# A change to a kernel

A Trainium2 kernel in raw Bass. Each change is traced through the code before it is run; then its result is given, and at the end why.

## The inputs

From the reference program:

~~~python
kernel_name = 'mk_lm_tower_d1_tok_ids1024_r4_c66f20'
~~~

The reference program's inputs, by name, type and shape:

~~~text
x: int32 [8, 512]
L0_tok_weight: float32 [8000, 256]
L0_attn_W_qkv: float32 [768, 256]
L0_attn_W_o: float32 [256, 256]
L0_ffn_gate_w: float32 [8, 256]
L0_ffn_expert_w: float32 [8, 256, 256]
~~~

## The kernel

This version passes the check below. Parts that the changes do not touch are left out, as marked.

~~~python
from contextlib import ExitStack
import numpy as np
import concourse.bass as bass
from concourse import mybir
F32 = mybir.dt.float32
BF16 = mybir.dt.bfloat16
I32 = mybir.dt.int32
U32 = mybir.dt.uint32
ALU = mybir.AluOpType
ACT = mybir.ActivationFunctionType
AX = mybir.AxisListType
P = 128
HEADS = 16
HEAD_DIM = 16
PAIRS = HEAD_DIM // 2
# ... lines 16 to 18 left out
GROUP = 4
TERMS = [(0, 0), (0, 1), (0, 2), (1, 0), (1, 1), (2, 0)]
TROWS = len(TERMS) * HEAD_DIM
MROWS = 3
class Seq:
    def __init__(self, c, q=None):
        self.c, self.q = c, q
        self.index = c if q is None else 2 * q + c
        self.parity = c % 2
    def plus(self, n):
        return Seq(self.c + n, self.q)
class Signal:
    def __init__(self, sem, per, primed=0):
        self.sem, self.per, self.primed = sem, per, primed
    def due(self, s, n):
        return s.q is not None or s.c * self.per + n > 0
    def at(self, s, n):
        value = s.c * self.per + n + self.primed
        assert value > 0, "nothing to wait for, or prime it"
        return value if s.q is None else s.index * self.per + (n + self.primed)
def tower(nc, x, weight, w_qk, w_v, w_o, w_gate, w_exp, rope, ident, identb, mask, tables, out):
    B, S, _ = out.shape
    DEPTH, D = weight.shape
    C = D // P
    T = S // P
    E = w_gate.shape[2]
    G = HEADS // GROUP
# ... lines 46 to 49 left out
    RT = 8
# ... lines 51 to 59 left out
    N1, N2 = len(U1), len(U2)
# ... lines 61 to 65 left out
    YB = (2, 3)
    with ExitStack() as ctx:
        def sb(name, shape, dt=F32):
            return ctx.enter_context(nc.sbuf_tensor(name, shape, dt))
        def signal(name, per, primed=0):
            return Signal(ctx.enter_context(nc.semaphore(name)), per, primed)
        wqk = sb("wqk", [P, C, 4, P])
        wv = sb("wv", [P, C, D])
        wo = sb("wo", [P, C, D])
# ... lines 75 to 77 left out
        idf = sb("idf", [P, P])
# ... lines 79 to 81 left out
        before = sb("before", [P, 2, P], BF16)
# ... lines 83 to 91 left out
        xn = sb("xn", [P, T, D])
        xnT = sb("xnT", [P, C, S])
        turn = sb("turn", [P, 4, S])
        qk = sb("qk", [P, 2, 2, S])
        parts = sb("parts", [P, 3, 2, 2, S], BF16)
        qs = [sb(f"qs{p}", [TROWS + MROWS, HEADS, S], BF16) for p in range(2)]
        ks = [sb(f"ks{p}", [TROWS + MROWS, HEADS, S], BF16) for p in range(2)]
        VN = T * HEADS * 2 * HEAD_DIM
        vbuf = sb("vbuf", [P, max(2 * VN, RT * W)])
        vaug = [vbuf[:, p * VN:(p + 1) * VN].rearrange("p (i h d) -> p i h d", i=T, h=HEADS)
                for p in range(2)]
        negm = sb("negm", [P, 2, T, GROUP])
        mrest = sb("mrest", [P, 2, T, GROUP])
        mparts = sb("mparts", [P, 2, T, MROWS, GROUP], BF16)
# ... lines 106 to 115 stand in the diff
        xr = sb("xr", [P, T, W])
        xn2 = xr[:, :, 0:D]
# ... lines 118 to 123 left out
        tw = turn[0:1, :, 0:NT * E]
        tn = qk[0:1, 0, :, :].rearrange("p a s -> p (a s)")[:, 0:8 * NT].rearrange("p (a n) -> p a n", n=NT)
# ... lines 126 to 132 stand in the diff
        consts = signal("front_consts", 0)
        consts2 = signal("later_consts", 0)
# ... lines 135 to 144 left out
        xt_rdy = signal("xT_ready", C)
        qk_ps = signal("qk_in_psum", 4)
        v_ps = signal("v_in_psum", 2)
        v_rdy = signal("v_ready", 2)
        turned = signal("rope_products", 8)
        roped = signal("rope_sums", 4)
        high = signal("high_parts", 2)
        less = signal("rests", 2)
        middle = signal("middle_parts", 2)
        low = signal("low_parts", 2)
        stacked = signal("stacked", 16 * 4 * len(TERMS))
# ... lines 156 to 159 left out
        mt_ps = signal("maxT_in_psum", G)
        mt_rdy = signal("maxT_ready", G)
        m_in = [signal(f"max_rows_in{p}", 16 * G // 2) for p in range(2)]
        s2_ps = signal("scoresT_in_psum", A2)
        exped = signal("exp_done", A2)
# ... lines 165 to 174 stand in the diff
        xn2_rdy = signal("xn2_ready", T)
        x2_ps = signal("x2T_in_psum", C)
        x2_rdy = signal("x2T_ready", C)
        g_ps = signal("gates_in_psum", 1, 1)
# ... lines 179 to 181 left out
        r_step = signal("route_step", 6, 1)
# ... lines 183 to 191 left out
        y_ps = signal("y_in_psum", RT, 2)
        y_rdy = signal("y_ready", RT, 2)
        y_out = [signal(f"y{u}_scattered", 16) for u in range(RT)]
        waited = signal("waited", 0)
# ... lines 196 to 212 left out
            return probs[:, k % RING, 0:n * w].rearrange("p (h w) -> p h w", w=w)
        def value(sig, rd, n):
# ... lines 215 to 220 stand in the diff
        def tile_no(rd, u):
            return rd[0] * RT + u if rd[1] is None else rd[1] * RT + (rd[0] * RT + u)
        def later_tiles(engine, tile):
# ... lines 224 to 228 left out
        def misc(m):
            return MB + m % 2
        @block.sync
        def _(sp):
            sp.dma_start(ids_all[:, 0:B, :], x).then_inc(ids_in.sem, 16)
            for dst, src in ((idf, ident), (wqk, w_qk), (trig, rope), (wv, w_v)):
                sp.dma_start(dst[:], src).then_inc(consts.sem, 16)
            for dst, src in ((idb, identb), (causal, mask[0]), (rank, mask[1]),
                             (before, tables[0]), (cnt, tables[1]), (tok, tables[2]), (tab, tables[3]), (wg, w_gate)):
# ... lines 238 to 257 stand in the diff
                sp.wait_ge(rows_in.sem, rows_in.at(f, 16 * T))
                sp.dma_start(res[f.parity][:, :, :], emb[f.parity][:, :, :]).then_inc(res_in.sem, 16)
# ... lines 260 to 287 stand in the diff
                    sp.wait_ge(routed.sem, routed.at(b, 16 * T))
                    sp.sem_inc(xr_free.sem, 1)
            schedule(sp, start, body, lambda s: None)
            def load(rd, u):
                row = sp.value_load(tiles[0:1, 0, bass.ds(tile_no(rd, u), 1)], min_val=0, max_val=E * CAP)
                if rd != (0, None):
                    sp.wait_ge(y_out[u].sem, value(y_out[u], rd, 0))
                sp.dma_start(xin[:, u, :], routed_rows[bass.ds(row, P), :]).then_inc(tile_in[u].sem, 16)
            sp.wait_ge(ta_step.sem, N_TA)
# ... lines 297 to 302 stand in the diff
                    sp.dma_start(routed_rows[E * CAP:E * CAP + P, :], pad).then_inc(padded.sem, 16)
                if n == NA - 3:
                    sp.wait_ge(tb_step.sem, 2)
                    for e in range(E // 2):
                        pad_rows(sp, e)
                load((n // RT, None), n % RT)
            sp.wait_ge(routed.sem, B * routed.per)
            sp.wait_ge(padded.sem, 16 * (E + 1))
            sp.wait_ge(tb_step.sem, N_TB)
            later_tiles(sp, load)
            for u in range(RT):
                sp.wait_ge(y_out[u].sem, NT // RT * 16)
        @block.gpsimd
        def _(pool):
# ... lines 317 to 338 left out
            def rope_sum(f, t, eo):
                pool.wait_ge(turned.sem, turned.at(f, 4 * t + eo + 3))
                if t == 0:
                    if low.due(f, 0):
                        pool.wait_ge(low.sem, low.at(f, 0))
                nc.gpsimd.tensor_tensor(qk[:, t, eo, :], turn[:, 2 * eo, :], turn[:, 2 * eo + 1, :],
                                        ALU.add if eo else ALU.subtract).then_inc(roped.sem, 1)
# ... lines 346 to 361 left out
            def base_tile(k, i):
                pool.wait_ge(xn2_rdy.sem, xn2_rdy.at(k, i + 1))
                nc.gpsimd.tensor_tensor(xr[:, i, D:2 * D], h2[:, i, :], xn2[:, i, :],
                                        ALU.add).then_inc(base.sem, 1)
            def route(k, i):
                if i == 0:
                    pool.wait_ge(p_rdy.sem, p_rdy.at(k, 1))
                    pool.wait_ge(base.sem, base.at(k, T))
                    pool.sem_inc(waited.sem, 1)
                nc.gpsimd.indirect_dma_start(
                    out=routed_rows, in_=xr[:, i, :], in_offset=None,
                    out_offset=bass.IndirectOffsetOnAxis(ap=pos[:, 1, i:i + 1].bitcast(U32), axis=0),
                    bounds_check=E * CAP - 1, oob_is_err=False).then_inc(routed.sem, 16)
            def start(s):
                f, n = s.plus(1), s.plus(2)
                for m in (f, n):
# ... lines 378 to 386 stand in the diff
                    mask_unit(s, t // N2, t % N2)
                    if not last:
# ... lines 389 to 392 left out
                            gather(n, t - 1)
                        if t in (6, 7):
# ... lines 395 to 416 stand in the diff
                nc.gpsimd.indirect_dma_start(
                    out=out_rows, in_=y[:, u, :], in_offset=None,
                    out_offset=bass.IndirectOffsetOnAxis(ap=xin[:, u, 2 * D:2 * D + 1].bitcast(U32), axis=0),
                    bounds_check=B * S - 1, oob_is_err=False).then_inc(y_out[u].sem, 16)
# ... lines 421 to 434 left out
        def _(act):
            def copy(dst, src, done):
                nc.scalar.activation(dst, src, ACT.Copy).then_inc(done.sem, 1)
            def xT(n, c):
# ... lines 439 to 452 stand in the diff
                    act.wait_ge(stacked.sem, stacked.at(f, 0))
                copy(parts[:, 0, t, :, :], qk[:, t, :, :], high)
            def middle_part(f, t):
                act.wait_ge(less.sem, less.at(f, t + 1))
                copy(parts[:, 1, t, :, :], qk[:, t, :, :], middle)
            def max_row(s, g, bank):
                act.wait_ge(mt_ps.sem, mt_ps.at(s, g + 1))
                used = m_in[g % 2]
                if used.due(s, 16 * (g // 2)):
                    act.wait_ge(used.sem, used.at(s, 16 * (g // 2)))
                copy(mrow[:, g % 2, :], ps[0:MROWS * GROUP, bank, 0:S // 2].bitcast(BF16), mt_rdy)
            def exp_unit(s, g, k):
# ... lines 465 to 469 left out
                if pv_done.due(s, last_use):
                    act.wait_ge(pv_done.sem, pv_done.at(s, last_use))
                nc.scalar.activation(probs[:, n % RING, 0:w], ps[:, S2B + n % 2, 0:w], ACT.Exp,
# ... lines 473 to 492 stand in the diff
                xT(f, 1)
                act.wait_ge(s_init.sem, N_INIT)
                for t in range(2):
# ... lines 496 to 501 stand in the diff
                xT(n, 0)
                xT(n, 1)
            def body(s, first, last):
                f, n = s.plus(1), s.plus(2)
                for t in range(A2):
                    g, k = t // N2, t % N2
                    exp_unit(s, g, k)
                    if k == 3 and not (first and g == 0):
                        out_T(s if g else s.plus(-1), (g - 1) % G)
                    if k == 5 and g < G - 1:
                        max_row(s, g + 1, misc((2, 8, 13)[g]))
                    if not last:
                        if t == 8:
# ... lines 515 to 535 stand in the diff
                copy(xinT[:, u % 2, :, :].rearrange("p c n -> p (c n)"), ps[:, u % 2, 0:D], xi_rdy)
            def tiles_T(a, b):
                for n in range(a, b):
                    tile_T((n // RT, None), n % RT)
            def end(s):
# ... lines 541 to 551 stand in the diff
                act.wait_ge(tb_step.sem, 2)
                for x_ in range(E // 2):
                    pad_rows(act, E // 2 + x_)
                    tiles_T(13 + x_, 14 + x_)
# ... lines 556 to 559 left out
        def _(dve):
            for p in range(2):
                nc.vector.memset(vaug[p], 1.0).then_inc(s_init.sem, 1)
            for sig in (n_step[1], r_step, h2_rdy, y_rdy):
                dve.sem_inc(sig.sem, sig.primed)
# ... lines 565 to 612 left out
            def products(f, t, x_):
                dve.wait_ge(qk_ps.sem, qk_ps.at(f, 2 * t + x_ + 1))
                if roped.due(f, 2 * t):
                    dve.wait_ge(roped.sem, roped.at(f, 2 * t))
                for eo in range(2):
                    nc.vector.tensor_tensor(turn[:, 2 * eo + x_, :], ps[:, misc(4 * t + x_), :],
                                            trig[:, (eo + x_) % 2, :], ALU.mult).then_inc(turned.sem, 1)
# ... lines 620 to 627 left out
            def split_max(s, g):
                dve.wait_ge(s1_max.sem, s1_max.at(s, (g + 1) * N1))
# ... lines 630 to 634 left out
                nc.vector.tensor_tensor(r, m, q[:, :, 0, :], ALU.subtract).then_inc(m_step.sem, 1)
                dve.wait_ge(m_step.sem, m_step.at(s, 3 * g + 2))
# ... lines 637 to 657 stand in the diff
                dve.wait_ge(res_in.sem, res_in.at(k, 16))
# ... lines 659 to 665 stand in the diff
            def choose(s):
                k = s.plus(-1)
                dve.wait_ge(g_ps.sem, g_ps.at(k, 1))
                sc = ps[:, misc(18), 0:T * E].rearrange("p (i e) -> p i e", e=E)
# ... lines 670 to 683 left out
            def positions(s):
# ... lines 685 to 689 left out
                bank = misc(18)
# ... lines 691 to 697 left out
                nc.vector.tensor_tensor(slot[:, 1, :, :], slot[:, 0, :, :], onehot[:, :, :], ALU.mult)\
                    .then_inc(r_step.sem, 1)
                dve.wait_ge(r_step.sem, r_step.at(k, 5))
                nc.vector.tensor_reduce(pos[:, 0, :], slot[:, 1, :, :], AX.X, ALU.add).then_inc(r_step.sem, 1)
                dve.wait_ge(r_step.sem, r_step.at(k, 6))
# ... lines 703 to 706 left out
            def start(s):
                f, n = s.plus(1), s.plus(2)
                for piece in range(11):
                    front_norm(f, piece)
                dve.wait_ge(consts.sem, 16 * N_CONST)
# ... lines 712 to 717 stand in the diff
                                            ALU.subtract).then_inc(less.sem, 1)
                for t in range(2):
                    dve.wait_ge(middle.sem, middle.at(f, t + 1))
                    nc.vector.tensor_tensor(parts[:, 2, t, :, :], qk[:, t, :, :], parts[:, 1, t, :, :],
                                            ALU.subtract).then_inc(low.sem, 1)
                dve.wait_ge(consts2.sem, 16 * N_CONST2)
# ... lines 724 to 729 left out
            def body(s, first, last):
                f, b, n = s.plus(1), s.plus(-1), s.plus(2)
                for t in range(A1):
                    if not last or t + LEAD < A1:
                        maximum(*ahead(s, t))
                    if t % N1 == 3 and not (last and t // N1 == G - 1):
                        split_max(*ahead(s, t)[0:2])
# ... lines 737 to 761 stand in the diff
            starts = cut(0, E)
            fills = cut(E, 32)
# ... lines 764 to 835 left out
            def tile_sum(rd, u):
                dve.wait_ge(y_ps.sem, value(y_ps, rd, u + 1))
                nc.vector.tensor_tensor(y[:, u, :], ps[:, YB[u % 2], 0:D], xin[:, u, D:2 * D],
                                        ALU.add).then_inc(y_rdy.sem, 1)
            def tile_sums(a, b):
                for n in range(a, b):
                    tile_sum((n // RT, None), n % RT)
# ... lines 843 to 849 stand in the diff
                residual(e, 1)
                for piece in range(11):
                    back_norm(s, piece)
                    if piece in (1, 3, 5, 7, 8, 9):
# ... lines 854 to 862 left out
                tile_sums(14, NA)
            schedule(dve, start, body, end)
# ... lines 865 to 871 stand in the diff
                for i in range(T):
                    mm = pe.transpose(ps[:, bank, i * P:(i + 1) * P], src[:, i, c * P:(c + 1) * P], idf[:, :])
                mm.then_inc(done.sem, 1)
            def turn_xn(n, c):
                pe.wait_ge(xn_rdy.sem, xn_rdy.at(n, T))
                turn_rows(xn, misc(23 + 2 * c), c, xt_ps)
            def project_qk(f, n, c):
                mm = pe.matmul(ps[:, misc((0, 1, 4, 5)[n]), :], wqk[:, c, n, :], xnT[:, c, :],
                               start=(c == 0), stop=(c == C - 1))
                if c == C - 1:
                    mm.then_inc(qk_ps.sem, 1)
            def tokens_by(src, w, bank, tile, done):
                for c in range(C):
                    mm = pe.matmul(ps[:, bank, tile % 2 * D:(tile % 2 + 1) * D], src[:, c, tile * P:(tile + 1) * P],
                                   w[:, c, :], start=(c == 0), stop=(c == C - 1))
                if tile % 2:
                    mm.then_inc(done.sem, 1)
            def turn_max(s, g, bank):
                pe.wait_ge(m_rdy.sem, m_rdy.at(s, g + 1))
                view = ps[0:MROWS * GROUP, bank, 0:S // 2].bitcast(BF16)
                for i in range(T):
# ... lines 893 to 903 stand in the diff
                w = (i + 1) * P
                bank = S1B + at % 3
                if at == 0:
                    pe.wait_ge(stacked.sem, stacked.at(s, stacked.per))
# ... lines 908 to 911 left out
                for x_ in range(n):
# ... lines 913 to 915 left out
                    mm = pe.matmul(ps[:, bank, (x_ + 1) * w - P:(x_ + 1) * w], idb[:, :],
                                   causal[:, :], start=False, stop=True)
                mm.then_inc(s1_ps.sem, 1)
            def pass2_unit(s, g, k):
# ... lines 920 to 926 left out
                for x_ in range(n):
                    hd = g * GROUP + h0 + x_
                    mm = pe.matmul(ps[:, S2B + at % 2, x_ * w:(x_ + 1) * w],
# ... lines 930 to 932 left out
            def pv(s, g, j):
# ... lines 934 to 939 left out
                for k in units:
                    _, h0, nh = U2[k]
                    pr = p_unit(g * N2 + k, U2[k])
                    for x_ in range(nh):
                        hh = h0 + x_
                        mm = pe.matmul(ps[32 * hh:32 * hh + 32, PVB, j * P:S],
                                       vaug[s.parity][:, j, g * GROUP + hh, :], pr[:, x_, :],
                                       start=(j == 0), stop=(j == T - 1))
                    mm.then_inc(pv_done.sem, 1)
            def gates(s):
                k = s.plus(-1)
# ... lines 951 to 957 stand in the diff
                pe.wait_ge(g_step.sem, g_step.at(s.plus(-1), g_step.per))
                for i in range(T + 1):
                    for j in range(min(i + 1, T)):
                        mm = pe.matmul(ps[:, misc(18), (T + i) * E:(T + i + 1) * E],
                                       before[:, 0 if i == j else 1, :], onehot[:, j, :],
                                       start=(j == 0), stop=(j == min(i, T - 1)))
                mm.then_inc(r_ps.sem, 1)
# ... lines 965 to 967 left out
            def start(s):
# ... lines 969 to 972 left out
                pe.wait_ge(xt_rdy.sem, xt_rdy.at(f, C))
# ... lines 974 to 977 left out
                pe.wait_ge(turned.sem, turned.at(f, 2))
                for c in range(C):
                    project_qk(f, 2, c)
                pe.wait_ge(turned.sem, turned.at(f, 4))
                for c in range(C):
                    project_qk(f, 3, c)
                pe.wait_ge(turned.sem, turned.at(f, 6))
# ... lines 985 to 992 stand in the diff
                    pass1_unit(*ahead(s, t))
                    if t == A1 - 5:
                        pe.wait_ge(v_rdy.sem, v_rdy.at(f, 2))
                        turn_max(f, 0, misc(19))
                pe.wait_ge(mt_rdy.sem, mt_rdy.at(f, 1))
                turn_xn(n, 0)
                pe.wait_ge(xt_rdy.sem, xt_rdy.at(n, 1))
                turn_xn(n, 1)
            def body(s, first, last):
                f, b, n = s.plus(1), s.plus(-1), s.plus(2)
                for t in range(A2):
# ... lines 1004 to 1013 left out
                    if t == 0 and not last:
                        if first:
                            pe.wait_ge(v_rdy.sem, v_rdy.at(s, 1))
                        else:
                            pe.wait_ge(r_step.sem, r_step.at(b, 0))
                        pe.wait_ge(xt_rdy.sem, xt_rdy.at(f, 1))
                        project_qk(f, 0, 0)
                    if t == 1 and not last:
                        pe.wait_ge(xt_rdy.sem, xt_rdy.at(f, 2))
                        project_qk(f, 0, 1)
                    if t in (2, 4) and not last:
                        project_qk(f, 1, t // 4)
                    if t == 5:
                        if not last:
                            pe.wait_ge(turned.sem, turned.at(f, 2))
# ... lines 1029 to 1130 stand in the diff
                pe.wait_ge(tile_in[u].sem, value(tile_in[u], rd, 16))
                pe.wait_ge(xi_rdy.sem, value(xi_rdy, rd, u - 1))
                for c in range(C):
                    mm = pe.transpose(ps[:, u % 2, c * P:(c + 1) * P], xin[:, u, c * P:(c + 1) * P], idf[:, :])
                mm.then_inc(xi_ps.sem, 1)
            def expert_tile(rd, u):
# ... lines 1137 to 1139 left out
                for c in range(C):
                    mm = pe.matmul(ps[:, YB[u % 2], 0:D], xinT[:, u % 2, c, :],
                                   we[:, c, bass.ds(e, 1), :].rearrange("p a d -> p (a d)"),
                                   start=(c == 0), stop=(c == C - 1))
                mm.then_inc(y_ps.sem, 1)
# ... lines 1145 to 1148 left out
                    expert_tile((n // RT, None), n % RT)
            def end(s):
# ... lines 1151 to 1169 stand in the diff
                    turn_rows(xn2, misc(16 + c), c, x2_ps)
                expert_tiles(8, 9)
# ... lines 1172 to 1184 left out
def kernel(x, L0_tok_weight, L0_attn_W_qkv, L0_attn_W_o, L0_ffn_gate_w, L0_ffn_expert_w):
# ... lines 1186 to 1188 left out
    D = L0_tok_weight.shape[1]
    B, S = x.shape
    E = L0_ffn_gate_w.shape[0]
    C = D // P
# ... lines 1193 to 1207 left out
    before = np.stack([np.triu(np.ones((P, P)), 1), np.ones((P, P))], axis=1).astype(ml_dtypes.bfloat16)
# ... lines 1209 to 1230 left out
~~~

## The check

Each version is built for the chip and then run in the instruction-level simulator with its race detector on. The run must end, and the outputs must be finite and agree with the reference within bounds. A version can fail by a data race, a semaphore race, a deadlock, NaN or inf, wrong values, a read of memory that it has not written, or a refusal by the build. The simulator fills memory that was never written with NaN and refuses most reads of bytes that still belong to an earlier tile. The race detector takes semaphore waits and drains, with what follows from them, as order. Queue order serves between TensorE's matmuls and transposes, except in the row-tile case below; on another engine it does not order a compute instruction's write after an earlier compute instruction's read, whatever the distance. It also counts as data races, when nothing orders them, two engines on one PSUM bank and 32-partition quadrant, reads included; two matmuls from different row tiles of one tiling mode into one bank and quadrant; and two Pool instructions in which different Q7 cores both read or both write the same 16 partitions, the cores being counted from each operand's start partition. A wait on an engine's compute instruction covers its earlier compute instructions. Most reads of SBUF or PSUM bytes last written under another tensor's name are refused, padding included.

## Change 1, to the kernel above

~~~diff
--- before.py
+++ after.py
@@ -106,10 +106,9 @@
         mrow = sb("mrow", [MROWS * GROUP, 2, S], BF16)
         probs = sb("probs", [P, RING, 512])
         oT = sb("oT", [P, 2, S])
-        rden = sb("rden", [P, 2, T * GROUP])
-        attn = sb("attn", [P, T, D])
+        araw = sb("araw", [P, 2, S])
         res = [sb(f"res{p}", [P, T, D]) for p in range(2)]
-        bT = sb("bT", [P, C, S])
+        aT = sb("aT", [P, C, S])
         h2 = sb("h2", [P, T, D])
         gate = sb("gate", [P, 2, T, E])
         gmax = sb("gmax", [P, 2, T])
@@ -126,7 +125,7 @@
         pad = probs[:, 0:2, :].rearrange("p a s -> p (a s)")[:, 0:W]
         y = probs[:, 4:8, :].rearrange("p a (b d) -> p (a b) d", d=D)
         xin = vbuf[:, 0:RT * W].rearrange("p (u w) -> p u w", w=W)
-        xinT = xnT.rearrange("p c s -> p (c s)")[:, 0:2 * D].rearrange("p (u c n) -> p u c n", u=2, c=C)
+        xinT = xn.rearrange("p i d -> p (i d)")[:, 0:2 * D].rearrange("p (u c n) -> p u c n", u=2, c=C)
         ps = ctx.enter_context(nc.psum_tensor("ps", [P, 8, 512], F32))
         NORM_STEPS = 2 * T + 2 + 3 * 3
         ids_in = signal("ids_in", 0)
@@ -165,10 +164,8 @@
         masked = signal("probs_masked", A2)
         pv_done = signal("pv_done", A2)
         ot_rdy = signal("oT_ready", G)
-        o_ps = signal("o_in_psum", G)
-        rd_rdy = signal("denominators", G)
-        at_rdy = signal("attn_ready", G)
-        aT_ps = signal("attnT_in_psum", C, 1)
+        o_in = [signal(f"outputs_moved{p}", 16 * G) for p in range(2)]
+        rd_rdy = signal("denominators_inverted", C)
         aT_rdy = signal("attnT_ready", C)
         wo_ps = signal("proj_in_psum", 2)
         h2_rdy = signal("h2_ready", 2, 1)
@@ -215,6 +212,16 @@
             c, r = rd
             base_value = c * sig.per + n + sig.primed
             return base_value if r is None else r * sig.per + base_value
+        def stack(engine, f, part, t):
+            part_rdy = (high, middle, low)[part]
+            engine.wait_ge(part_rdy.sem, part_rdy.at(f, t + 1))
+            dst = (qs, ks)[t][f.parity]
+            for n, term in enumerate(TERMS):
+                if term[t] == part:
+                    for eo in range(2):
+                        r = n * HEAD_DIM + eo * PAIRS
+                        engine.dma_start(dst[r:r + PAIRS, :, :], parts[:, part, t, eo, :])\
+                            .then_inc(stacked.sem, 16)
         def pad_rows(engine, e):
             row = engine.value_load(cnt_i[0:1, e:e + 1], min_val=e * CAP, max_val=(e + 1) * CAP - P)
             engine.dma_start(routed_rows[bass.ds(row, P), :], pad).then_inc(padded.sem, 16)
@@ -238,20 +245,19 @@
                 sp.dma_start(dst[:], src).then_inc(consts2.sem, 16)
             for p in range(2):
                 sp.dma_start(ks[p][TROWS:TROWS + MROWS, :, :], tables[4]).then_inc(consts2.sem, 16)
-            def stack(f, part, t):
-                part_rdy = (high, middle, low)[part]
-                sp.wait_ge(part_rdy.sem, part_rdy.at(f, t + 1))
-                dst = (qs, ks)[t][f.parity]
-                for n, term in enumerate(TERMS):
-                    if term[t] == part:
-                        for eo in range(2):
-                            r = n * HEAD_DIM + eo * PAIRS
-                            sp.dma_start(dst[r:r + PAIRS, :, :], parts[:, part, t, eo, :])\
-                                .then_inc(stacked.sem, 16)
             def max_rows(s, g):
                 sp.wait_ge(mt_rdy.sem, mt_rdy.at(s, g + 1))
                 sp.dma_start(qs[s.parity][TROWS:TROWS + MROWS, g * GROUP:(g + 1) * GROUP, :],
                              mrow[:, g % 2, :]).then_inc(m_in[g % 2].sem, 16)
+            def move_out(s, g):
+                sp.wait_ge(ot_rdy.sem, ot_rdy.at(s, g + 1))
+                used = g // 2
+                if aT_rdy.due(s, used):
+                    sp.sem_inc(waited.sem, 1)
+                    sp.wait_ge(aT_rdy.sem, aT_rdy.at(s, used))
+                half = slice(g % 2 * (P // 2), (g % 2 + 1) * (P // 2))
+                for x_ in range(2):
+                    sp.dma_start(araw[half, x_, :], oT[x_:P:2, g % 2, :]).then_inc(o_in[g % 2].sem, 16)
             def keep_residual(f, s):
                 if h2_rdy.due(s, 0):
                     sp.wait_ge(h2_rdy.sem, h2_rdy.at(s, 0))
@@ -260,28 +266,32 @@
             def start(s):
                 f = s.plus(1)
                 keep_residual(f, s)
+                sp.dma_start(wo[:], w_o).then_inc(consts2.sem, 16)
                 for part in range(3):
-                    stack(f, part, 0)
-                    stack(f, part, 1)
-                sp.dma_start(wo[:], w_o).then_inc(consts2.sem, 16)
+                    stack(sp, f, part, 0)
                 max_rows(f, 0)
                 sp.dma_start(we[:], w_exp).then_inc(experts_in.sem, 16)
             def body(s, first, last):
                 f, b = s.plus(1), s.plus(-1)
+                if not first:
+                    move_out(b, G - 1)
                 max_rows(s, 1)
                 if not last:
                     if s2_ps.due(s, 0):
                         sp.wait_ge(s2_ps.sem, s2_ps.at(s, 0))
-                    stack(f, 0, 0)
-                    stack(f, 1, 0)
+                    stack(sp, f, 0, 0)
+                    stack(sp, f, 1, 0)
+                move_out(s, 0)
                 max_rows(s, 2)
                 if not last:
-                    stack(f, 0, 1)
-                    stack(f, 2, 0)
-                    stack(f, 1, 1)
-                    stack(f, 2, 1)
+                    stack(sp, f, 0, 1)
+                    stack(sp, f, 2, 0)
+                    stack(sp, f, 1, 1)
+                    stack(sp, f, 2, 1)
                     keep_residual(f, s)
+                move_out(s, 1)
                 max_rows(s, 3)
+                move_out(s, 2)
                 if not last:
                     max_rows(f, 0)
                 if not first:
@@ -297,6 +307,7 @@
             sp.wait_ge(pv_done.sem, (B - 1) * pv_done.per)
             for n in range(NA):
                 if n == VN // W:
+                    move_out(Seq(B - 1), G - 1)
                     sp.wait_ge(pv_done.sem, B * pv_done.per)
                 if n == RT:
                     sp.wait_ge(tb_step.sem, 1)
@@ -378,9 +389,6 @@
                     gather_start(m)
                     for i in range(T):
                         gather(m, i)
-                for t in range(2):
-                    for eo in range(2):
-                        rope_sum(f, t, eo)
             def body(s, first, last):
                 f, b, n = s.plus(1), s.plus(-1), s.plus(2)
                 for t in range(A2):
@@ -395,22 +403,19 @@
                             rope_sum(f, 0, t - 6)
                         if t == 9:
                             rest(f, 0)
-                        if t in (13, 14):
-                            rope_sum(f, 1, t - 13)
-                        if t == 15:
+                        if t in (12, 13):
+                            rope_sum(f, 1, t - 12)
+                        if t == 14:
                             low_part(f, 0)
-                        if t == 17:
+                        if t == 16:
                             rest(f, 1)
-                        if t == 20:
+                        if t == 19:
                             low_part(f, 1)
                     if not first:
-                        if 33 <= t < 33 + T:
-                            base_tile(b, t - 33)
-                        if t in (41, 42):
-                            route(b, t - 41)
-                        if t == 43:
-                            route(b, 2)
-                            route(b, 3)
+                        if 30 <= t < 30 + T:
+                            base_tile(b, t - 30)
+                        if 37 <= t < 37 + T:
+                            route(b, t - 37)
             def scatter(rd, u):
                 pool.wait_ge(y_rdy.sem, value(y_rdy, rd, u + 1))
                 pool.sem_inc(waited.sem, 1)
@@ -439,14 +444,16 @@
                 act.wait_ge(xt_ps.sem, xt_ps.at(n, c + 1))
                 if v_ps.due(n, 0):
                     act.wait_ge(v_ps.sem, v_ps.at(n, 0))
+                if n.c > 1 and g_ps.due(n.plus(-3), 1):
+                    act.wait_ge(g_ps.sem, g_ps.at(n.plus(-3), 1))
                 copy(xnT[:, c, :], ps[:, misc(23 + 2 * c), :], xt_rdy)
             def v_half(s, k):
                 f = s.plus(1)
                 act.wait_ge(v_ps.sem, v_ps.at(f, k + 1))
                 if pv_done.due(s, 0):
                     act.wait_ge(pv_done.sem, pv_done.at(s, 0))
-                copy(vaug[f.parity][:, 2 * k:2 * k + 2, :, 0:HEAD_DIM],
-                     ps[:, misc(12 + 3 * k), :].rearrange("p (i h d) -> p i h d", i=2, d=HEAD_DIM), v_rdy)
+                copy(vaug[f.parity][:, 2 * k:2 * k + 2, :, :].rearrange("p i h (d a) -> p i h d a", a=2)[:, :, :, :, 0],
+                     ps[:, misc(12 - k), :].rearrange("p (i h d) -> p i h d", i=2, d=HEAD_DIM), v_rdy)
             def high_part(f, t):
                 act.wait_ge(roped.sem, roped.at(f, 2 * t + 2))
                 if stacked.due(f, 0):
@@ -473,20 +480,16 @@
                                      scale=HEAD_DIM ** -0.5).then_inc(exped.sem, 1)
             def out_T(s, g):
                 act.wait_ge(pv_done.sem, pv_done.at(s, (g + 1) * N2))
-                if o_ps.due(s, g - 1):
-                    act.wait_ge(o_ps.sem, o_ps.at(s, g - 1))
+                moved = o_in[g % 2]
+                if moved.due(s, 32 * (g // 2)):
+                    act.wait_ge(moved.sem, moved.at(s, 32 * (g // 2)))
                 copy(oT[:, g % 2, :], ps[:, PVB, :], ot_rdy)
-            def attn_T(s, c):
-                k = s.plus(-1)
-                act.wait_ge(aT_ps.sem, aT_ps.at(k, c + 1))
-                if g_ps.due(k, 0):
-                    act.wait_ge(g_ps.sem, g_ps.at(k, 0))
-                copy(bT[:, c, :], ps[:, misc(6 + c), :], aT_rdy)
             def x2_T(s, c):
                 k = s.plus(-1)
                 act.wait_ge(x2_ps.sem, x2_ps.at(k, c + 1))
-                act.wait_ge(wo_ps.sem, wo_ps.at(k, 2))
-                copy(bT[:, c, :], ps[:, misc(16 + c), :], x2_rdy)
+                if s.c < B - 1:
+                    act.wait_ge(v_ps.sem, v_ps.at(s.plus(1), 2))
+                copy(xnT[:, c, :], ps[:, misc(16 + c), :], x2_rdy)
             def start(s):
                 f, n = s.plus(1), s.plus(2)
                 xT(f, 0)
@@ -496,6 +499,8 @@
                     high_part(f, t)
                 for t in range(2):
                     middle_part(f, t)
+                for part in range(3):
+                    stack(act, f, part, 1)
                 v_half(s, 0)
                 v_half(s, 1)
                 max_row(f, 0, misc(19))
@@ -515,21 +520,19 @@
                             high_part(f, 0)
                         if t == 11:
                             middle_part(f, 0)
-                        if t == 16:
+                        if t == 14:
                             high_part(f, 1)
-                        if t == 19:
+                        if t == 18:
                             middle_part(f, 1)
-                        if t in (26, 31):
-                            v_half(s, t // 31)
+                        if t in (23, 25):
+                            v_half(s, t // 25)
                         if t == 38:
                             max_row(f, 0, misc(19))
-                        if t in (42, 43):
-                            xT(n, t - 42)
+                        if t in (41, 42):
+                            xT(n, t - 41)
                     if not first:
-                        if t in (13, 15):
-                            attn_T(s, t // 15)
-                        if t in (34, 35):
-                            x2_T(s, t - 34)
+                        if t in (29, 31):
+                            x2_T(s, t // 31)
             def tile_T(rd, u):
                 act.wait_ge(xi_ps.sem, value(xi_ps, rd, u + 1))
                 act.wait_ge(y_ps.sem, value(y_ps, rd, u - 1))
@@ -541,11 +544,7 @@
                 e = s.plus(1)
                 act.sem_inc(xi_rdy.sem, xi_rdy.primed)
                 out_T(s, G - 1)
-                tiles_T(0, 1)
-                attn_T(e, 0)
-                attn_T(e, 1)
-                tiles_T(1, 3)
-                tiles_T(3, 9)
+                tiles_T(0, 9)
                 x2_T(e, 0)
                 x2_T(e, 1)
                 tiles_T(9, 13)
@@ -637,21 +636,15 @@
                 nc.vector.tensor_copy(q[:, :, 1, :], r).then_inc(m_step.sem, 1)
                 dve.wait_ge(m_step.sem, m_step.at(s, 3 * g + 3))
                 nc.vector.tensor_tensor(q[:, :, 2, :], r, q[:, :, 1, :], ALU.subtract).then_inc(m_rdy.sem, 1)
-            def divide(s, g, bank):
-                dve.wait_ge(o_ps.sem, o_ps.at(s, g + 1))
-                o = ps[:, bank, :].rearrange("p (n d) -> p n d", d=2 * HEAD_DIM)
-                r = rden[:, g % 2, :]
-                nc.vector.reciprocal(r, o[:, :, HEAD_DIM]).then_inc(rd_rdy.sem, 1)
-                dve.wait_ge(rd_rdy.sem, rd_rdy.at(s, g + 1))
-                if g == 0:
-                    if aT_ps.due(s, 0):
-                        dve.wait_ge(aT_ps.sem, aT_ps.at(s, 0))
-                w = GROUP * HEAD_DIM
-                nc.vector.tensor_tensor(
-                    attn[:, :, g * w:(g + 1) * w].rearrange("p i (h d) -> p i h d", d=HEAD_DIM),
-                    ps[:, bank, :].rearrange("p (i h d) -> p i h d", i=T, d=2 * HEAD_DIM)[:, :, :, 0:HEAD_DIM],
-                    r.rearrange("p (i h a) -> p i h a", i=T, a=1).to_broadcast([P, T, GROUP, HEAD_DIM]),
-                    ALU.mult).then_inc(at_rdy.sem, 1)
+            def divide(s, c):
+                for moved in o_in:
+                    dve.wait_ge(moved.sem, moved.at(s, 32 * (c + 1)))
+                if c == 0 and wo_ps.due(s, 0):
+                    dve.wait_ge(wo_ps.sem, wo_ps.at(s, 0))
+                nc.vector.reciprocal(araw[:, 1, :], araw[:, 1, :]).then_inc(rd_rdy.sem, 1)
+                dve.wait_ge(rd_rdy.sem, rd_rdy.at(s, c + 1))
+                nc.vector.tensor_tensor(aT[:, c, :], araw[:, 0, :], araw[:, 1, :], ALU.mult)\
+                    .then_inc(aT_rdy.sem, 1)
             def residual(s, half):
                 k = s.plus(-1)
                 dve.wait_ge(wo_ps.sem, wo_ps.at(k, half + 1))
@@ -659,7 +652,7 @@
                 if base.due(k, 0):
                     dve.wait_ge(base.sem, base.at(k, 0))
                 nc.vector.tensor_tensor(h2[:, 2 * half:2 * half + 2, :], res[k.parity][:, 2 * half:2 * half + 2, :],
-                                        ps[:, misc(10 + half), :].rearrange("p (i d) -> p i d", i=2),
+                                        ps[:, misc(6 + half), :].rearrange("p (i d) -> p i d", i=2),
                                         ALU.add).then_inc(h2_rdy.sem, 1)
             def over(v):
                 return v.unsqueeze(2).to_broadcast([P, T, E])
@@ -712,6 +705,10 @@
                 for t in range(2):
                     products(f, t, 0)
                     products(f, t, 1)
+                    for eo in range(2):
+                        dve.wait_ge(turned.sem, turned.at(f, 4 * t + eo + 3))
+                        nc.vector.tensor_tensor(qk[:, t, eo, :], turn[:, 2 * eo, :], turn[:, 2 * eo + 1, :],
+                                                ALU.add if eo else ALU.subtract).then_inc(roped.sem, 1)
                 for t in range(2):
                     dve.wait_ge(high.sem, high.at(f, t + 1))
                     nc.vector.tensor_tensor(qk[:, t, :, :], qk[:, t, :, :], parts[:, 0, t, :, :],
@@ -737,25 +734,25 @@
                     if not last:
                         if t in (1, 4):
                             products(f, 0, t // 4)
-                        if t in (9, 12):
-                            products(f, 1, t // 12)
-                        for piece in {16: (0,), 17: (1,), 18: (2, 3), 20: (4, 5), 22: (6, 7), 23: (8,),
-                                      33: (9,), 34: (10,)}.get(t, ()):
+                        if t in (8, 11):
+                            products(f, 1, t // 11)
+                        for piece in {10: (0,), 12: (1,), 13: (2, 3), 17: (4, 5), 18: (6, 7), 32: (8,), 33: (9,),
+                                      35: (10,)}.get(t, ()):
                             front_norm(n, piece)
                     if not first:
                         if t == 7:
-                            divide(b, G - 1, misc(3))
-                        if t in (20, 23):
-                            residual(s, t // 23)
-                        for piece in {21: (0,), 22: (1,), 24: (2, 3), 26: (4, 5), 27: (6, 7), 28: (8,), 30: (9,),
-                                      31: (10,)}.get(t, ()):
+                            divide(b, 1)
+                        if t in (14, 19):
+                            residual(s, t // 19)
+                        for piece in {15: (0,), 16: (1,), 20: (2,), 21: (3,), 22: (4, 5), 23: (6, 7), 24: (8,),
+                                      26: (9,), 27: (10,)}.get(t, ()):
                             back_norm(b, piece)
-                        if t == 37:
+                        if t == 34:
                             choose(s)
-                        if t == 39:
+                        if t == 36:
                             positions(s)
-                    if t in (18, 29, 40):
-                        divide(s, t // N1 - 1, misc((9, 14, 21)[t // N1 - 1]))
+                    if t == 29:
+                        divide(s, 0)
             k = [0]
             def cut(at, n):
                 return tab[:, at:at + n]
@@ -843,7 +840,7 @@
             def end(s):
                 e = s.plus(1)
                 first_tiles()
-                divide(s, G - 1, misc(3))
+                divide(s, 1)
                 make_pad()
                 tile_sums(0, 2)
                 residual(e, 0)
@@ -865,7 +862,7 @@
             later_tiles(dve, tile_sum)
         @block.tensor
         def _(pe):
-            for sig in (aT_ps, g_ps, y_ps):
+            for sig in (g_ps, y_ps):
                 pe.sem_inc(sig.sem, sig.primed)
             pe.wait_ge(consts.sem, 16 * N_CONST)
             def turn_rows(src, bank, c, done):
@@ -893,11 +890,6 @@
                     mm = pe.transpose(view[:, i * P:(i + 1) * P],
                                       mparts[:, g % 2, i, :, :].rearrange("p a h -> p (a h)"), idb[:, :])
                 mm.then_inc(mt_ps.sem, 1)
-            def turn_out(s, g, bank):
-                pe.wait_ge(ot_rdy.sem, ot_rdy.at(s, g + 1))
-                for i in range(T):
-                    mm = pe.transpose(ps[:, bank, i * P:(i + 1) * P], oT[:, g % 2, i * P:(i + 1) * P], idf[:, :])
-                mm.then_inc(o_ps.sem, 1)
             def pass1_unit(s, g, k):
                 i, h0, n = U1[k]
                 at = g * N1 + k
@@ -951,7 +943,7 @@
                 pe.wait_ge(x2_rdy.sem, x2_rdy.at(k, C))
                 for i in range(T):
                     for c in range(C):
-                        mm = pe.matmul(ps[:, misc(18), i * E:(i + 1) * E], bT[:, c, i * P:(i + 1) * P],
+                        mm = pe.matmul(ps[:, misc(18), i * E:(i + 1) * E], xnT[:, c, i * P:(i + 1) * P],
                                        wg[:, c, :], start=(c == 0), stop=(c == C - 1))
                 mm.then_inc(g_ps.sem, 1)
             def ranks(s):
@@ -985,8 +977,8 @@
                 tokens_by(xnT, wv, misc(12), 0, v_ps)
                 tokens_by(xnT, wv, misc(12), 1, v_ps)
                 pe.wait_ge(turned.sem, turned.at(f, 8))
-                tokens_by(xnT, wv, misc(15), 2, v_ps)
-                tokens_by(xnT, wv, misc(15), 3, v_ps)
+                tokens_by(xnT, wv, misc(11), 2, v_ps)
+                tokens_by(xnT, wv, misc(11), 3, v_ps)
                 pe.wait_ge(s_init.sem, N_INIT)
                 pe.wait_ge(consts2.sem, 16 * N_CONST2)
                 for t in range(A1 - LEAD, A1):
@@ -1029,102 +1021,70 @@
                         else:
                             pe.wait_ge(r_step.sem, r_step.at(b, 0))
                         turn_max(s, 1, misc(2))
-                    if t == 7 and not first:
-                        if not last:
-                            pe.wait_ge(turned.sem, turned.at(f, 4))
+                    if t in (7, 8) and not last:
+                        pe.wait_ge(mt_rdy.sem, mt_rdy.at(s, 2))
+                        project_qk(f, 2, t - 7)
+                    if t in (9, 11) and not last:
+                        pe.wait_ge(turned.sem, turned.at(f, 4))
+                        project_qk(f, 3, t // 11)
+                    if t in (13, 14) and not first:
+                        pe.wait_ge(aT_rdy.sem, aT_rdy.at(b, C))
+                        if last:
+                            pe.wait_ge(mt_rdy.sem, mt_rdy.at(s, 2))
                         else:
-                            pe.wait_ge(xt_rdy.sem, xt_rdy.at(f, 2))
-                        turn_out(b, G - 1, misc(3))
-                    if t in (8, 9) and not last:
-                        pe.wait_ge(mt_rdy.sem, mt_rdy.at(s, 2))
-                        project_qk(f, 2, t - 8)
-                    if t in (11, 12) and not last:
-                        if first:
-                            pe.wait_ge(turned.sem, turned.at(f, 4))
-                        else:
-                            pe.wait_ge(at_rdy.sem, at_rdy.at(b, G))
-                        project_qk(f, 3, t - 11)
-                    if t == 13 and not first:
-                        pe.wait_ge(at_rdy.sem, at_rdy.at(b, G))
-                        if not last:
                             pe.wait_ge(turned.sem, turned.at(f, 6))
-                        else:
-                            pe.wait_ge(mt_rdy.sem, mt_rdy.at(s, 2))
-                        turn_rows(attn, misc(6), 0, aT_ps)
-                    if t == 15 and not first:
-                        if not last:
-                            pe.wait_ge(turned.sem, turned.at(f, 8))
-                        turn_rows(attn, misc(7), 1, aT_ps)
+                        tokens_by(aT, wo, misc(6), t - 13, wo_ps)
                     if t == 16:
                         if first:
                             pe.wait_ge(turned.sem, turned.at(f, 6))
                         else:
-                            pe.wait_ge(aT_rdy.sem, aT_rdy.at(b, 1))
+                            pe.wait_ge(h2_rdy.sem, h2_rdy.at(b, 1))
                         turn_max(s, 2, misc(8))
-                    if t == 18:
+                    if t in (18, 19) and not first:
+                        if last:
+                            pe.wait_ge(xt_rdy.sem, xt_rdy.at(f, 2))
+                        else:
+                            pe.wait_ge(turned.sem, turned.at(f, 8))
+                        tokens_by(aT, wo, misc(7), t - 16, wo_ps)
+                    if t in (22, 23) and not last:
+                        pe.wait_ge(mt_rdy.sem, mt_rdy.at(s, 3))
+                        tokens_by(xnT, wv, misc(12), t - 22, v_ps)
+                    if t in (24, 25) and not last:
                         if first:
                             pe.wait_ge(turned.sem, turned.at(f, 8))
                         else:
-                            pe.wait_ge(aT_rdy.sem, aT_rdy.at(b, 2))
-                        turn_out(s, 0, misc(9))
-                    if t in (19, 20) and not first:
-                        pe.wait_ge(aT_rdy.sem, aT_rdy.at(b, C))
-                        pe.wait_ge(mt_rdy.sem, mt_rdy.at(s, 3))
-                        tokens_by(bT, wo, misc(10), t - 19, wo_ps)
-                    if t in (22, 23) and not first:
-                        pe.wait_ge(at_rdy.sem, at_rdy.at(s, 1))
-                        tokens_by(bT, wo, misc(11), t - 20, wo_ps)
-                    if t in (25, 26) and not last:
-                        if first:
+                            pe.wait_ge(h2_rdy.sem, h2_rdy.at(b, 2))
+                        tokens_by(xnT, wv, misc(11), t - 22, v_ps)
+                    if t == 27:
+                        if last:
+                            pe.wait_ge(h2_rdy.sem, h2_rdy.at(b, 2))
+                        else:
+                            pe.wait_ge(v_rdy.sem, v_rdy.at(f, 2))
+                        turn_max(s, 3, misc(13))
+                    if t == 29 and not first:
+                        pe.wait_ge(xn2_rdy.sem, xn2_rdy.at(b, T))
+                        if last:
                             pe.wait_ge(mt_rdy.sem, mt_rdy.at(s, 3))
                         else:
-                            pe.wait_ge(h2_rdy.sem, h2_rdy.at(b, 1))
-                        tokens_by(xnT, wv, misc(12), t - 25, v_ps)
-                    if t == 27:
-                        if first:
-                            pe.wait_ge(at_rdy.sem, at_rdy.at(s, 1))
-                        else:
-                            pe.wait_ge(h2_rdy.sem, h2_rdy.at(b, 2))
-                        turn_max(s, 3, misc(13))
-                    if t == 29:
-                        if last:
-                            pe.wait_ge(h2_rdy.sem, h2_rdy.at(b, 1))
-                        else:
                             pe.wait_ge(v_rdy.sem, v_rdy.at(f, 1))
-                        turn_out(s, 1, misc(14))
-                    if t in (30, 31) and not last:
+                        turn_rows(xn2, misc(16), 0, x2_ps)
+                    if t == 31 and not first:
                         pe.wait_ge(mt_rdy.sem, mt_rdy.at(s, 4))
-                        tokens_by(xnT, wv, misc(15), t - 28, v_ps)
-                    if t == 34 and not first:
-                        pe.wait_ge(xn2_rdy.sem, xn2_rdy.at(b, T))
-                        pe.wait_ge(at_rdy.sem, at_rdy.at(s, 2))
-                        turn_rows(xn2, misc(16), 0, x2_ps)
-                    if t == 35 and not first:
-                        if last:
-                            pe.wait_ge(mt_rdy.sem, mt_rdy.at(s, 4))
-                        else:
-                            pe.wait_ge(v_rdy.sem, v_rdy.at(f, 2))
                         turn_rows(xn2, misc(17), 1, x2_ps)
-                    if t == 37 and not first:
+                    if t == 33 and not first:
                         gates(s)
+                    if t == 36 and not first:
+                        ranks(s)
                     if t == 38 and not last:
                         if first:
-                            pe.wait_ge(v_rdy.sem, v_rdy.at(f, 2))
+                            pe.wait_ge(mt_rdy.sem, mt_rdy.at(s, 4))
                         else:
                             pe.wait_ge(x2_rdy.sem, x2_rdy.at(b, 2))
                         turn_max(f, 0, misc(19))
-                    if t == 39 and not first:
-                        ranks(s)
-                    if t == 40:
-                        if not last:
-                            pe.wait_ge(mt_rdy.sem, mt_rdy.at(f, 1))
-                        else:
-                            pe.wait_ge(x2_rdy.sem, x2_rdy.at(b, 2))
-                        turn_out(s, 2, misc(21))
+                    if t == 41 and not last:
+                        pe.wait_ge(mt_rdy.sem, mt_rdy.at(f, 1))
+                        turn_xn(n, 0)
                     if t == 42 and not last:
-                        pe.wait_ge(at_rdy.sem, at_rdy.at(s, 3))
-                        turn_xn(n, 0)
-                    if t == 43 and not last:
                         pe.wait_ge(xt_rdy.sem, xt_rdy.at(n, 1))
                         turn_xn(n, 1)
             def turn_tile(rd, u):
@@ -1151,19 +1111,14 @@
                 e = s.plus(1)
                 pv(s, G - 1, 2)
                 pv(s, G - 1, 3)
-                pe.wait_ge(at_rdy.sem, at_rdy.at(s, 3))
-                turn_out(s, G - 1, misc(3))
                 pe.wait_ge(ta_step.sem, N_TA)
                 pe.wait_ge(experts_in.sem, 16)
                 turn_tile((0, None), 0)
-                pe.wait_ge(at_rdy.sem, at_rdy.at(s, G))
-                pe.wait_ge(r_step.sem, r_step.at(s, 0))
-                turn_rows(attn, misc(6), 0, aT_ps)
-                turn_rows(attn, misc(7), 1, aT_ps)
                 expert_tiles(0, 2)
                 pe.wait_ge(aT_rdy.sem, aT_rdy.at(s, C))
+                pe.wait_ge(r_step.sem, r_step.at(s, 0))
                 for tile in range(T):
-                    tokens_by(bT, wo, misc(10 + tile // 2), tile, wo_ps)
+                    tokens_by(aT, wo, misc(6 + tile // 2), tile, wo_ps)
                 expert_tiles(2, 8)
                 pe.wait_ge(xn2_rdy.sem, xn2_rdy.at(s, T))
                 for c in range(C):
~~~

### Trace

1. Hunks in order.
 - Buffers: `rden`, `attn` and `bT` go; `araw` [P,2,S] and `aT` [P,C,S] come. `xinT` becomes a view of `xn`.
 - Signals: `o_ps`, `at_rdy` and `aT_ps` go; `o_in[p]` has per 64, `rd_rdy` has per 2.
 - `stack` takes an engine. SP gains `move_out`, and the first ks stacking goes to ACT.
 - Pool: the start-up rope sums leave for DVE; body slots move.
 - ACT: `xT` gains a `g_ps` wait, `v_half` writes even columns, `out_T` waits on `o_in`, `x2_T` writes `xnT`.
 - DVE: `divide` works on `araw`, `residual` reads misc(6)/(7), slots move.
 - PE: `turn_out` and the attn transposes go, `gates` reads `xnT`, and misc banks are dealt anew.

2. Layout. Do values and ones land right? `vaug` is memset to 1.0, and `v_half` writes index 0 of each pair, so of a head's 32 columns the even ones are values and the odd ones are ones. pv puts head hh at PSUM partitions 32hh..32hh+31. `oT[x_:P:2, ...]` has 64 partitions: x_=0 values, x_=1 denominators. Head hh, dim d lands on araw partition 64*(g%2)+16hh+d, with c = g//2. This is channel 64g+16hh+d, which `wo[:, c]` expects. The step of two partitions is in dim 0, and a DMA does it; the compute operands on `araw` step one row.

3. `o_in` counts. Two DMAs of 16 per group make 32, and two groups per parity make 64. `divide(s,0)` waits for 64s+32 on both, `divide(s,1)` for 64s+64. Can a later DMA fill an earlier count? `move_out(s,2)` waits `aT_rdy.at(s,1)` = 2s+1, after `divide(s,0)`; `move_out(s+1,0)` waits 2s+2. `out_T(s,2)` waits 64s+32 before `oT` slot 0 is rewritten, and the next move needs its `ot_rdy`. Each wait is for a full multiple, as the Trainium skill's DMA page asks ("Why a DMA increments its semaphore by 16"). In-place reciprocal to multiply is held by `rd_rdy`.

4. `aT` reuse. `divide(s,0)` waits `wo_ps.at(s,0)` = 2s, both projections of the previous batch. `divide(s,1)` follows it, before wo for s reads.

5. Even misc bank, middle body. t0 misc(0) after `r_step.at(b,0)`; t5 misc(2) after turned 2; t7 misc(4) after `mt_rdy(s,2)`; t13 misc(6) after turned 6; t16 misc(8) after `h2_rdy(b,1)`; t22 misc(12) after `mt_rdy(s,3)`; t29 misc(16) after `v_rdy(f,1)`; t33 misc(18) after `x2_rdy(k,C)`. Each wait is the previous tenant's reader.

6. Odd bank. misc(1) after xt_rdy 2; t9 misc(5) after turned 4; t18 misc(7) after turned 8; t24 misc(11) after `h2_rdy(b,2)`; t27 misc(13) after `v_rdy(f,2)`; t31 misc(17) after `mt_rdy(s,4)`; t38 misc(19) after x2_rdy 2; t41 misc(23) after `mt_rdy(f,1)`; t42 misc(25) after `xt_rdy(n,1)`.

7. First and last bodies. First: t16 turned 6, t24 turned 8, t38 `mt_rdy(s,4)`. Last: t13 `mt_rdy(s,2)`, t18 `xt_rdy(f,2)`, t27 `h2_rdy(b,2)`, t29 `mt_rdy(s,3)`. At the end, misc(6) follows `r_step.at(s,0)`; misc(7)'s tenant, misc(17), was read before `gates` passed x2_rdy 2. Banks match the readers: `v_half` 12-k, `residual` 6+half.

8. `xnT` now has two writers. Can `x2_T` overwrite what v projection reads? It waits `v_ps.at(s.plus(1),2)`, and PE's q/k reads are earlier. Can `xT(n)` overwrite what gates reads? n-3 is b: `g_ps.at(b,1)`. For s=0, n.c=2 and due(-1,1) is 0, rightly skipped. In start n.c is at most 1. In the last body there is no v projection, and the `x2_ps` wait covers PE's earlier reads; for `x2_T(e)` it covers gates of the last body.

9. `xinT` on `xn`. The printed last PE reader of `xn` is `turn_xn`, long before; `tile_T` waits `xi_ps`, a later PE instruction. The DVE writes of `xn` came before that transpose through `xn_rdy`. Lines 118 to 123 are left out, so other views of `xn` cannot be checked.

10. Start-up. DVE's sums wait turned 3 and 4 (turn rows 0,1 then 2,3). `products(f,1,0)` waits roped 2 before rewriting `turn`. Pool's first sum for f=1 waits `low.at(1,0)` and turned, so the write to `qk` is ordered. The fifth `roped` increment needs DVE to have seen 4. Both queues add to `stacked`, and PE waits the full per. ACT waits `low` from DVE, which needs only `middle`, issued earlier on ACT.

11. Circular waits? N2 is 11 by the placing of units (k==3 at t=3,14,25,36). SP's `move_out(b,3)` needs ACT t3; `divide(b,1)` DVE t7; PE wo t13; residual DVE t14; PE t16. `move_out(s,0)` needs ACT t14 and `max_rows(s,2)` ACT t16. `keep_residual` needs DVE t19; `move_out(s,1)` ACT t25; `max_rows(s,3)` ACT t27; `divide(s,0)` DVE t29; `move_out(s,2)` ACT t36. Rope: DVE t8/t11, pool t12/13, ACT t14, pool t16, ACT t18, pool t19. Routing: ACT t31, PE t33, DVE t34, PE t36, DVE t36, pool t37. All run forward.

12. The tail. SP loads tiles 0 to 2, then `move_out(...,G-1)`, needing only `out_T` at ACT's head and `aT_rdy` from t29. PE's experts 0 and 1 precede its aT wait; DVE's `divide` precedes `tile_sums(0,2)`. `make_pad` overwrites `probs`: the removed `o_ps` wait is replaced by pv_done → `out_T` → `o_in` → `divide`. `turn_tile` into banks 0/1 lost `at_rdy`, but `ta_step` is a later DVE signal.

13. Signal asserts. `at(s,0)` without priming needs s.c ≥ 1 in the loop; `s2_ps.at(s,0)` already requires it. `g_ps.at(n-3,1)` is then at least 2. Space: 4096 bytes of `attn` against 4096 of `araw`, with `rden` gone.

14. Weighing. No fault found in the printed lines. The riskiest new access is `x2_T` writing `xnT`, closed by `v_ps.at(s.plus(1), 2)` on one side and `g_ps.at(n.plus(-3), 1)` on the other. The unseen aliases and norm pieces leave some doubt. The forecast is that the version passes.

Verdict before the run: it passes the check (chance of passing: 77 in 100).

### Result

The version passed the check.

## Why change 1 passed

A near version failed with a semaphore race:

~~~text
SemaphoreRace: Activation (I-3251) waits for semaphore $138 outputs_moved >= 928, which can be met by SP (I-349) (incremented it to 912), SP (I-350) (incremented it to 928) and also by SP (I-355) (incremented it to 944), SP (I-356) (incremented it to 960): on hardware the wait may pass after either.
~~~

From that version to this one:

~~~diff
--- before.py
+++ after.py
@@ -165,5 +165,5 @@
         pv_done = signal("pv_done", A2)
         ot_rdy = signal("oT_ready", G)
-        o_in = signal("outputs_moved", 16 * 2 * G)
+        o_in = [signal(f"outputs_moved{p}", 16 * G) for p in range(2)]
         rd_rdy = signal("denominators_inverted", C)
         aT_rdy = signal("attnT_ready", C)
@@ -254,8 +254,9 @@
                 used = g // 2
                 if aT_rdy.due(s, used):
+                    sp.sem_inc(waited.sem, 1)
                     sp.wait_ge(aT_rdy.sem, aT_rdy.at(s, used))
                 half = slice(g % 2 * (P // 2), (g % 2 + 1) * (P // 2))
                 for x_ in range(2):
-                    sp.dma_start(araw[half, x_, :], oT[x_:P:2, g % 2, :]).then_inc(o_in.sem, 16)
+                    sp.dma_start(araw[half, x_, :], oT[x_:P:2, g % 2, :]).then_inc(o_in[g % 2].sem, 16)
             def keep_residual(f, s):
                 if h2_rdy.due(s, 0):
@@ -480,11 +481,11 @@
             def out_T(s, g):
                 act.wait_ge(pv_done.sem, pv_done.at(s, (g + 1) * N2))
-                if o_in.due(s, 32 * (g - 1)):
-                    act.wait_ge(o_in.sem, o_in.at(s, 32 * (g - 1)))
+                moved = o_in[g % 2]
+                if moved.due(s, 32 * (g // 2)):
+                    act.wait_ge(moved.sem, moved.at(s, 32 * (g // 2)))
                 copy(oT[:, g % 2, :], ps[:, PVB, :], ot_rdy)
             def x2_T(s, c):
                 k = s.plus(-1)
                 act.wait_ge(x2_ps.sem, x2_ps.at(k, c + 1))
-                act.wait_ge(v_ps.sem, v_ps.at(s, 2))
                 if s.c < B - 1:
                     act.wait_ge(v_ps.sem, v_ps.at(s.plus(1), 2))
@@ -637,5 +638,6 @@
                 nc.vector.tensor_tensor(q[:, :, 2, :], r, q[:, :, 1, :], ALU.subtract).then_inc(m_rdy.sem, 1)
             def divide(s, c):
-                dve.wait_ge(o_in.sem, o_in.at(s, 64 * (c + 1)))
+                for moved in o_in:
+                    dve.wait_ge(moved.sem, moved.at(s, 32 * (c + 1)))
                 if c == 0 and wo_ps.due(s, 0):
                     dve.wait_ge(wo_ps.sem, wo_ps.at(s, 0))
~~~

The easiest place to break is the reuse of `oT`. `out_T(s, 2)` overwrites slot 0, so both moves of group 0 must have finished, while group 1's moves may be in flight.

The near version had one semaphore, with 128 per batch. Its ACT wait was `o_in.at(s, 32 * (g - 1))`, and 928 = 7·128 + 32 is batch 7, g = 2. I-349 and I-350 (912, 928) are then likely group 0's two moves, and I-355 and I-356 (944, 960) group 1's. Nothing held group 1's moves until that wait had passed or until group 0's moves had completed, so either pair could supply the count.

The rule is in the message. The Trainium skill's DMA page gives the reason: two DMAs in flight on one semaphore can fill each other's count, so each in-flight slot needs its own.

Here `.then_inc(o_in[g % 2].sem, 16)` separates the slots. `out_T(7, 2)` waits on `o_in[0]` for 7·64 + 32 = 480. That semaphore next rises in `move_out(s, 2)`, which waits `ot_rdy.at(s, g + 1)`, the copy behind this very wait. Both moves of one group still share a semaphore, but every wait asks for both.

For DVE, groups 2 and 3 wait `aT_rdy.at(s, used)` = 2s + 1, and the next batch's groups 0 and 1 wait 2s + 2, each increment coming after the matching `divide`.

The trace in hindsight. The forecast was right. Step 3 decided it: it asked whether a later DMA could fill an earlier count and closed that with `ot_rdy` and `aT_rdy`. It did not say that the parity split is what makes the ACT wait sound, and step 14 named the writes to `xnT` as the riskiest access instead.

Three points in step 12 rest on left-out lines: "tiles 0 to 2" needs `W`, the order of `ta_step` needs `first_tiles`, and the write to `probs` needs `make_pad`. Step 9 marked its own gap, other views of `xn`. The pass settles these doubts for the check, not for the chip.

To carry over. When DMAs that fill alternate slots report completion to a semaphore, check for each wait that every DMA of another slot that raises the same semaphore and is not counted by the wait, and the slot's own next DMA, is ordered after that wait or after the completion of the DMAs that the wait counts.
